# A change to a kernel

A Trainium2 kernel in raw Bass. Each change is traced through the code before it is run; then its result is given, and at the end why.

## The inputs

From the reference program:

~~~python
kernel_name = 'mk_decoder_postln_d2_seqx_r4_27cb67'
~~~

The reference program's inputs, by name, type and shape:

~~~text
x: float32 [2, 1024, 256]
ctx_1024: float32 [2, 77, 256]
mask_BxS2_ik0: int32 [2, 77]
mask_Bx1x1xS2_ff1: float32 [2, 1, 1, 77]
L0_attn_W_in: float32 [256, 256]
L0_attn_W_router: float32 [4, 256]
L0_attn_W_kv: float32 [256, 256]
L0_attn_W_beta: float32 [128, 256]
L0_attn_b_beta: float32 [4, 32]
L0_attn_W_q: float32 [32, 256]
L0_attn_W_out: float32 [256, 32]
L0_xattn_Wq: float32 [256, 256]
L0_xattn_bq: float32 [256]
L0_xattn_Wk: float32 [256, 256]
L0_xattn_bk: float32 [256]
L0_xattn_Wv: float32 [256, 256]
L0_xattn_bv: float32 [256]
L0_xattn_Wo: float32 [256, 256]
L0_xattn_bo: float32 [256]
L0_ffn_proj: float32 [256, 16]
L0_ffn_C1: float32 [16, 128]
L0_ffn_Win1: float32 [257, 128]
L0_ffn_Wout1: float32 [1024, 128]
L0_ffn_C2: float32 [16, 128]
L0_ffn_Win2: float32 [1025, 128]
L0_ffn_Wout2: float32 [256, 128]
L1_attn_W_qkv: float32 [256, 3072]
L1_attn_W_out: float32 [1024, 256]
L1_xattn_wq: float32 [256, 256]
L1_xattn_bq: float32 [256]
L1_xattn_wk: float32 [256, 256]
L1_xattn_bk: float32 [256]
L1_xattn_wv: float32 [256, 256]
L1_xattn_bv: float32 [256]
L1_xattn_wo: float32 [256, 256]
L1_xattn_bo: float32 [256]
L1_ffn_w_gate: float32 [704, 256]
L1_ffn_w_up: float32 [704, 256]
L1_ffn_w_down: float32 [256, 704]
~~~

## The kernel

This version passes the check below. Parts that the changes do not touch are left out, as marked.

~~~python
import concourse.bass as bass
from concourse import mybir
from contextlib import ExitStack
F32 = mybir.dt.float32
BF16 = mybir.dt.bfloat16
I32 = mybir.dt.int32
ALU = mybir.AluOpType
ACT = mybir.ActivationFunctionType
AX = mybir.AxisListType
P = 128
B, T, D = 2, 1024, 256
KT = D // P
NB, NS = 4, 32
GT = 256
NG = T // GT
GN = B * GT
# ... lines 17 to 19 left out
GCH = GT // CH
# ... lines 21 to 40 left out
def wait_apart(eng, passed, sem, value):
    value = eng.compute_val(value)
    eng.wait_ge(*passed)
    eng.wait_ge(sem, value)
class Links:
# ... lines 46 to 57 left out
class Room:
# ... lines 59 to 61 left out
    def sb(self, name, shape, dt=F32):
        return self.ctx.enter_context(self.nc.sbuf_tensor(f"{self.stage}_{name}", shape, dt))
    def ps(self, name, shape):
        return self.ctx.enter_context(self.nc.psum_tensor(f"{self.stage}_{name}", shape, F32))
    def sem(self, name):
        self.sems.append(self.ctx.enter_context(self.nc.semaphore(f"{self.stage}_{name}")))
# ... lines 68 to 110 left out
class StepsIn:
    STORED = 16 * (1 + B * NB + 1)
    PER_LOAD = 16 * (NB + 1)
    def __init__(self, room, k_rows, coef_rows):
# ... lines 115 to 117 left out
        self.gate = room.sb("gate", [P, 2, GT, B])
        self.loaded = [room.sem("in_loaded0"), room.sem("in_loaded1")]
        self.stored = [room.sem("rows_stored0"), room.sem("rows_stored1")]
    def load(self, sp, c):
        h = c % 2
        for n in range(NB):
            sp.dma_start(self.keys[n * NS:(n + 1) * NS, h, :, :, :].rearrange("p b s j -> p b (s j)"),
                         self.k_rows[n, :, bass.ts(c, CH), :].rearrange("b s j -> b (s j)").partition_broadcast(NS))\
              .then_inc(self.loaded[h], 16)
        sp.dma_start(self.cbuf[:, h, :, :, :].rearrange("p k b s -> p (k b s)"), self.coef_rows[c, :, :]).then_inc(self.loaded[h], 16)
def project(nc, ident, shift, corner, qmask, xT, w_inT, w_krT, w_q4T, w_vT, w_betaT, b_beta, k_rows, coef_rows, gate_rows,
            w_last, qbd, steps_in):
    NKR = P + NB
    with ExitStack() as ctx:
# ... lines 132 to 135 left out
        xin, xp = sb("xin", [P, KT, B, GT]), sb("xp", [P, KT, GN])
        ebeta, inv = sb("ebeta", [P, GN]), sb("inv", [P, GN])
        coef2, krow2, gate2 = steps_in.coef, steps_in.krow, steps_in.gate
        wsh = sb("wsh", [P, B, GT + 1])
# ... lines 140 to 150 left out
        loaded, x_loaded, stored = sem("loaded"), sem("x_loaded"), steps_in.stored
# ... lines 152 to 163 left out
        def _(sp):
# ... lines 165 to 167 left out
            def load(g):
                for k in range(KT):
                    sp.dma_start(xin[:, k, :, :], xT[k * P:(k + 1) * P, :, bass.ts(g, GT)]).then_inc(x_loaded, 16)
            def store(g):
                done = stored[g % 2]
                sp.wait_ge(rows_ready, g + 1)
                for b in range(B):
                    for n in range(NB):
                        sp.dma_start(k_rows[n, b, bass.ts(g, GT), :].rearrange("(j p) c -> p j c", p=P),
                                     krow2[:, g % 2, 2 * b:2 * b + 2, n, :]).then_inc(done, 16)
                sp.wait_ge(gate_ready, g + 1)
                sp.dma_start(gate_rows[:, bass.ts(g, GT), :], gate2[:, g % 2, :, :]).then_inc(done, 16)
                sp.wait_ge(feat_ready, g + 1)
                sp.dma_start(coef_rows[bass.ts(g, GCH), :, :].rearrange("c p f -> p c f"),
                             coef2[:, g % 2, :, :, :, :].rearrange("p c k b s -> p c (k b s)")).then_inc(done, 16)
            load(0)
            for g in range(NG):
                if g < NG - 1:
                    sp.wait_ge(in_ready, g + 1)
                    load(g + 1)
                if g == 2:
                    sp.wait_ge(stored[0], steps_in.STORED)
                    for c in range(2):
                        steps_in.load(sp, c)
                store(g)
        @block.tensor
        def _(pe):
# ... lines 195 to 204 left out
            for g in range(NG):
                pe.wait_ge(xp_ready, (g + 1) * KT)
                for w, to, ready in ((wbeta, 3, beta_ready), (wv, 2, v_ready)):
# ... lines 208 to 211 left out
                    mm.then_inc(ready, 1)
# ... lines 213 to 222 left out
                if g < NG - 1:
# ... lines 224 to 237 left out
        def _(act):
# ... lines 239 to 245 left out
            for g in range(NG):
# ... lines 247 to 255 left out
                if g < NG - 1:
                    take_in(g + 1)
                act.wait_ge(spread, g + 1)
                if g >= 2:
                    act.wait_ge(stored[g % 2], steps_in.STORED)
# ... lines 261 to 263 left out
        def _(dve):
# ... lines 265 to 276 left out
            for g in range(NG):
# ... lines 278 to 286 left out
                for b in range(B):
                    ins = dve.tensor_tensor(
                        qbd[:, g * GN:(g + 1) * GN].rearrange("p (t s b) -> p t s b", s=2, b=B)[:, :, :, b],
                        bank[0][:, b * GT:(b + 1) * GT].rearrange("p (t s) -> p t s", s=2),
                        bcast(qmask[:, :].rearrange("p (s b) -> p s b", b=B)[:, :, b], 1, GT // 2), ALU.mult)
# ... lines 292 to 323 left out
                if g >= 2:
                    dve.wait_ge(stored[g % 2], steps_in.STORED)
# ... lines 326 to 343 left out
                link(dve.tensor_copy(wsh[:, :, 1:GT + 1], bank[6][:, :].rearrange("p (b t) -> p b t", b=B)))
                link(dve.tensor_copy(steps(WPREV), wsh[:, :, 0:GT].rearrange("p b (c s) -> p b c s", c=GCH)))
                link(dve.tensor_copy(wsh[:, :, 0], wsh[:, :, GT]))
                dve.tensor_copy(w_last[:, :], wsh[:, :, GT]).then_inc(feat_ready, 1)
                link.close()
def in_turns(*chains):
    chains = list(chains)
    while chains:
        chains = [c for c in chains if next(c, chains) is not chains]
class Chain:
    TILES = GT // P
# ... lines 355 to 362 left out
CTILES = Chain.TILES
class ChainLinks(Links):
# ... lines 365 to 373 left out
class Norm:
    LINKS = 3
    def __init__(self, ch, name, src, x, y_ready, half, free=None, bank=3):
        self.ch, self.src, self.x, self.y_ready, self.half, self.free, self.bank = ch, src, x, y_ready, half, free, bank
        self.stats = ch.sb(name + "_stats", [P, CTILES, 6])
        self.mv, self.rstd, self.var = ch.sb(name + "_mv", [P, CTILES, 2]), ch.sb(name + "_rstd", [P, CTILES]), ch.sb(name + "_var", [P, CTILES])
        self.var_ready, self.rstd_ready, self.ready, self.links = (
            ch.sem(name + "_var_ready"), ch.sem(name + "_rstd_ready"), ch.sem(name + "_ready"), ch.sem(name + "_links"))
    def dve(self, dve, g):
        link = ChainLinks(dve, self.links, self.LINKS, g)
        if self.free:
            yield
            dve.wait_ge(self.free, g * 16 + 16)
        yield
        dve.wait_ge(self.y_ready, g + 1)
        for j in range(CTILES):
            ins = dve.tensor_tensor(self.x[:, j, :], self.src[:, j, :], self.ch.y(j, self.bank), ALU.add)
        yield from link(ins)
        for j in range(CTILES):
            ins = dve.bn_stats(self.stats[:, j, :], self.x[:, j, :])
        yield from link(ins, (self.y_ready, 1))
        for j in range(CTILES):
            ins = dve.bn_aggr(self.mv[:, j, :], self.stats[:, j, :])
        yield from link(ins)
        dve.tensor_scalar(self.var[:, :], self.mv[:, :, 1], LN_EPS, None, ALU.add).then_inc(self.var_ready, 1)
        yield
        dve.wait_ge(self.rstd_ready, g + 1)
        for j in range(CTILES):
            ins = dve.tensor_scalar(self.x[:, j, :], self.x[:, j, :], self.mv[:, j, 0:1], self.rstd[:, j:j + 1],
                                    ALU.subtract, ALU.mult)
        ins.then_inc(self.ready, 1)
        link.close()
    def pool(self, pool, g):
        yield
        pool.wait_ge(self.var_ready, g + 1)
        pool.tensor_tensor(self.rstd[:, :], self.var[:, :], self.half[:, 0:CTILES], ALU.pow).then_inc(self.rstd_ready, 1)
class Flip:
    def __init__(self, ch, name, x, x_ready, xT, ident, stride=0):
        self.ch, self.x, self.x_ready, self.xT, self.ident, self.stride = ch, x, x_ready, xT, ident, stride
        self.flipped, self.ready = ch.sem(name + "_flipped"), ch.sem(name + "_ready")
    def pe(self, pe, g):
        yield
        pe.wait_ge(self.x_ready, g + 1)
        for k in range(KT):
            for j in range(CTILES):
                mm = pe.transpose(self.ch.banks[2][:, k * GT + j * P:k * GT + (j + 1) * P], self.x[:, j, k * P:(k + 1) * P], self.ident[:, :])
        mm.then_inc(self.flipped, 1)
    def act(self, act, g):
        yield
        act.wait_ge(self.flipped, g + 1)
        to = self.xT[:, :, bass.ts(g, GT)] if self.stride else self.xT[:, :, :]
        act.activation(to, self.ch.banks[2][:, :].rearrange("p (k t) -> p k t", k=KT), ACT.Copy).then_inc(self.ready, 1)
class ContextWeights:
    LOADS = 16 * 11
    def __init__(self, room, name, keep_masked, banks, ident, ones, blockmask, headmask):
# ... lines 429 to 436 left out
        self.bias3, self.onesb = sb("bias3", [P, B, S2], BF16), sb("onesb", [P, GT], BF16)
# ... lines 438 to 445 left out
    def load(self, sp, wq, wk, wv, wo, bq, bk, bv, bo, ctxT, mask):
        for i, w in enumerate((wq, wk, wv, wo)):
            sp.dma_start(self.w[:, i, :, :], w.rearrange("(k p) c -> p k c", p=P)).then_inc(self.loaded, 16)
        for i, b in enumerate((bq, bk)):
            sp.dma_start(self.bqk[:, i, :], b).then_inc(self.loaded, 16)
        for i, b in enumerate((bv, bo)):
            sp.dma_start(self.bvo[:, i, :], b.rearrange("(o c) -> o c", o=1)).then_inc(self.loaded, 16)
        for k in range(KT):
            sp.dma_start(self.ctxT[:, k, :, :], ctxT[k * P:(k + 1) * P, :, :]).then_inc(self.loaded, 16)
        to = self.mask[:, :, :].bitcast(I32) if not self.keep_masked else self.mask[:, :, :]
        sp.dma_start(to, mask.partition_broadcast(P)).then_inc(self.loaded, 16)
# ... lines 457 to 511 left out
class CrossAttention:
    BANK_HEADS = ((0, 6), (6, 12), (12, 16))
    def __init__(self, ch, w):
        self.ch, self.w = ch, w
        sb, sem = (lambda n, s, dt=F32: ch.sb("xa_" + n, s, dt)), (lambda n: ch.sem("xa_" + n))
        self.q, self.qb, self.prob = sb("q", [P, KT, GT]), sb("qb", [P, KT, GT], BF16), sb("prob", [S2, KT, QUADS, 2, GT])
        self.top, self.wide_top, self.topT = sb("top", [P, CTILES, H]), sb("wide_top", [P, CTILES, P]), sb("topT", [P, GT])
        self.rden, self.aT = sb("rden", [P, KT, GT]), sb("aT", [P, KT, GT])
# ... lines 520 to 523 left out
    def pe(self, pe, g, xT, x_flipped):
# ... lines 525 to 527 left out
        for f in range(KT):
            for k in range(KT):
                mm = pe.matmul(banks[3][:, f * GT:(f + 1) * GT], w.w[:, 0, k, f * P:(f + 1) * P], xT[:, k, :], start=(k == 0), stop=(k == KT - 1))
# ... lines 531 to 551 left out
        for f in range(KT):
# ... lines 553 to 557 left out
            for e in range(2):
                for c in range(QUADS):
                    rows = slice(c * QUAD, c * QUAD + 3)
                    pe.matmul(banks[c][0:S2, e * GT:(e + 1) * GT], w.bias3[rows, b, :], w.onesb[rows, :], start=True, stop=False)
                for c in range(QUADS):
                    rows = slice(c * QUAD, (c + 1) * QUAD)
                    pe.matmul(banks[c][0:S2, e * GT:(e + 1) * GT], w.keys[rows, f, b, e, :], self.q[rows, f, :], start=False, stop=False)
                for c in range(QUADS):
                    rows = slice(c * QUAD, (c + 1) * QUAD)
                    mm = pe.matmul(banks[c][0:S2, e * GT:(e + 1) * GT], w.minus[rows, 2 * f + e, :], self.topT[rows, :], start=False, stop=True)
# ... lines 568 to 570 left out
        for f in range(KT):
            for bank, of in ((0, lambda c, e: w.vals[:, f, b, c, e, :]), (1, lambda c, e: w.headmask[0:S2, e, 0:QUAD])):
                for e in range(2):
                    for c in range(QUADS):
                        mm = pe.matmul(banks[bank][c * QUAD:(c + 1) * QUAD, f * GT:(f + 1) * GT], of(c, e), self.prob[:, f, c, e, :],
# ... lines 576 to 584 left out
    def act(self, act, g):
        w, banks = self.w, self.ch.banks
        yield
        act.wait_ge(self.q_made, g + 1)
        for to in (self.qb, self.q):
            for f in range(KT):
                ins = act.activation(to[:, f, :], banks[3][:, f * GT:(f + 1) * GT], ACT.Identity, bias=w.bqk[:, 0, f:f + 1])
        ins.then_inc(self.q_ready, 1)
        yield
        act.wait_ge(self.top_made, g + 1)
        act.activation(self.topT[:, :], banks[3][:, 0:GT], ACT.Copy).then_inc(self.topT_ready, 1)
        for f in range(KT):
            yield
            act.wait_ge(self.s_ready, g * KT + (f + 1))
            for c in range(QUADS):
                act.activation(self.prob[:, f, c, :, :].rearrange("s e t -> s (e t)"), banks[c][0:S2, :], ACT.Exp, scale=HD ** -0.5)\
                   .then_inc(self.p_ready, 1)
    LINKS = 1 + 1
    def dve(self, dve, g):
        link = ChainLinks(dve, self.links, self.LINKS, g)
        banks = self.ch.banks
        for j in range(CTILES):
            yield
            dve.wait_ge(self.r_ready, g * CTILES + (j + 1))
            for bank, (h0, h1) in zip(banks, self.BANK_HEADS):
                ins = dve.tensor_reduce(self.top[:, j, h0:h1], bank[:, 0:(h1 - h0) * S2].rearrange("p (h s) -> p h s", h=h1 - h0), AX.X, ALU.max)
            if j < CTILES - 1:
                ins.then_inc(self.r_taken, 1)
            else:
                yield from link(ins)
        for j in range(CTILES):
            ins = dve.tensor_copy(self.wide_top[:, j, :].rearrange("p (c r) -> p c r", c=QUADS)[:, :, 0:2 * KT].rearrange("p c (f e) -> p f c e", f=KT),
                                  self.top[:, j, :].rearrange("p (f c e) -> p f c e", f=KT, c=QUADS))
        ins.then_inc(self.top_ready, 1)
        yield
        dve.wait_ge(self.a_made, g + 1)
        yield from link(dve.reciprocal(self.rden[:, :, :].rearrange("p f t -> p (f t)"), banks[1][:, :]))
        dve.tensor_tensor(self.aT[:, :, :].rearrange("p f t -> p (f t)"), banks[0][:, :], self.rden[:, :, :].rearrange("p f t -> p (f t)"), ALU.mult)\
           .then_inc(self.a_ready, 1)
        link.close()
class EntmaxWeights:
# ... lines 626 to 634 left out
    def load(self, sp, proj, c1, win1, wout1T, c2, win2, wout2T):
        def go(to, src):
            sp.dma_start(to, src).then_inc(self.loaded, 16)
        go(self.proj[:, :, :], proj.rearrange("(k p) c -> p k c", p=P))
        go(self.c[:, 0, :], c1)
        go(self.c[:, 1, :], c2)
        go(self.w1[:, :, :], win1[0:D, :].rearrange("(k p) c -> p k c", p=P))
        go(self.b1[:, :], win1[D:D + 1, :].rearrange("o r -> r o"))
        go(self.o1[:, :], wout1T)
        go(self.w2[:, :, :], win2[0:O1, :].rearrange("(k p) c -> p k c", p=P))
        go(self.b2[:, :], win2[O1:O1 + 1, :].rearrange("o r -> r o"))
        go(self.o2[:, :], wout2T)
# ... lines 647 to 654 left out
class Beside:
    def __init__(self, *parts):
        self.parts, self.at = list(parts), None
    def until(self, step):
        while self.parts:
            base, part = self.parts[0]
            if self.at is None:
                self.at = base + next(part)
            if self.at > step:
                return
            slot = next(part, None)
            self.at = None if slot is None else base + slot
            if slot is None:
                self.parts.pop(0)
class StepLinks:
# ... lines 670 to 676 left out
class StepNorm:
    def __init__(self, room, name, x, y, y_ready, half):
# ... lines 679 to 681 left out
        self.var_ready, self.rstd_ready, self.low_ready, self.ready = (
            room.sem(name + "_var_ready"), room.sem(name + "_rstd_ready"), room.sem(name + "_low_ready"), room.sem(name + "_ready"))
    def dve(self, dve, i, link, at):
        yield at
        dve.wait_ge(self.y_ready, i + 1)
        dve.bn_stats(self.stats[:, 0, :], self.y[0])
        yield at + 0.5
        ins = dve.bn_stats(self.stats[:, 1, :], self.y[1])
        yield from link(ins, at + 1)
        dve.bn_aggr(self.mv[:, 0, :], self.stats[:, 0, :])
        yield at + 1.5
        ins = dve.bn_aggr(self.mv[:, 1, :], self.stats[:, 1, :])
        yield from link(ins, at + 2)
        dve.tensor_scalar(self.var[:, :], self.mv[:, :, 1], LN_EPS, None, ALU.add).then_inc(self.var_ready, 1)
        yield at + 4
        dve.wait_ge(self.rstd_ready, i + 1)
        dve.scalar_tensor_tensor(self.low[:, :], self.mv[:, :, 0], -1.0, self.rstd[:, :], ALU.mult, ALU.mult).then_inc(self.low_ready, 1)
    def pool(self, pool, i):
        pool.wait_ge(self.var_ready, i + 1)
        pool.tensor_tensor(self.rstd[:, :], self.var[:, :], self.half[:, 0:B], ALU.pow).then_inc(self.rstd_ready, 1)
    def act(self, act, i, at):
        yield at
        act.wait_ge(self.low_ready, i + 1)
        act.activation(self.x[:, 0, :], self.y[0], ACT.Identity, bias=self.low[:, 0:1], scale=self.rstd[:, 0:1])
        yield at + 1
        act.activation(self.x[:, 1, :], self.y[1], ACT.Identity, bias=self.low[:, 1:2], scale=self.rstd[:, 1:2]).then_inc(self.ready, 1)
class StepLayer:
# ... lines 709 to 711 left out
    def __init__(self, room, banks, acc, context, experts, ident, half, root, wout, xT_all, read_summed):
# ... lines 713 to 727 left out
        self.x_loaded, self.gate_loaded, self.stored = sem("x_loaded"), sem("gate_loaded"), sem("stored")
# ... lines 729 to 745 left out
        self.norm1 = StepNorm(room, "st_norm1", self.x, [k[0][:, 0:D], k[1][:, 0:D]], self.y1_ready, half)
        self.norm2 = StepNorm(room, "st_norm2", self.x, [k[0][:, 0:D], k[1][:, 0:D]], self.y2_ready, half)
        self.norm3 = StepNorm(room, "st_norm3", self.x, [k[2][:, 0:D], k[3][:, 0:D]], self.y3_ready, half)
    def turn(self, pe, i, norm, bank, at):
        yield at
        pe.wait_ge(norm.ready, i + 1)
# ... lines 752 to 755 left out
    def scores(self, pe, f):
        w, banks = self.w, self.banks
        for e in range(2):
            for j in range(B):
                part = slice(j * P, (j + 1) * P)
# ... lines 761 to 764 left out
                for c in range(QUADS):
                    rows = slice(c * QUAD, (c + 1) * QUAD)
                    pe.matmul(banks[c][0:S2, (e * B + j) * P:(e * B + j + 1) * P], w.keys[rows, f, j, e, :], self.q[rows, f, part],
                              start=False, stop=False)
                for c in range(QUADS):
                    rows = slice(c * QUAD, (c + 1) * QUAD)
                    mm = pe.matmul(banks[c][0:S2, (e * B + j) * P:(e * B + j + 1) * P], w.minus[rows, 2 * f + e, :], self.topT[rows, part],
# ... lines 772 to 785 left out
    def pe(self, pe, i):
        w, ff, banks, y = self.w, self.f, self.banks, self.norm1.y
# ... lines 788 to 794 left out
        yield from self.turn(pe, i, self.norm1, banks[3], self.TURN1)
# ... lines 796 to 835 left out
        for j in range(B):
            pe.matmul(self.norm2.y[j], w.ones[0:1, 0:P], w.bvo[:, 1, :], start=True, stop=False)
            pe.matmul(self.norm2.y[j], self.ident[:, :], self.x[:, j, :], start=False, stop=False)
        for f in range(KT):
            yield (self.OUT - 3, self.OUT)[f]
            pe.wait_ge(self.a_ready, KT * i + f + 1)
            for j in range(B):
                mm = pe.matmul(self.norm2.y[j], self.aT[:, f, j * P:(j + 1) * P], w.w[:, 3, f, :], start=False, stop=(f == KT - 1))
        mm.then_inc(self.y2_ready, 1)
        yield from self.turn(pe, i, self.norm2, banks[2], self.TURN2)
        yield self.GATE
        pe.wait_ge(self.xT_ready, 2 * i + 2)
        for j in range(B):
            for k in range(KT):
                pe.matmul(banks[3][:, j * E16:(j + 1) * E16], self.xT[:, k, j * P:(j + 1) * P], ff.proj[:, k, :], start=(k == 0), stop=(k == KT - 1))
        for k in range(KT):
            mm = pe.matmul(banks[4][:, 0:2 * P], ff.w1[:, k, :], self.xT[:, k, :], start=(k == 0), stop=(k == KT - 1))
# ... lines 853 to 860 left out
        for n in range(2):
            mm = pe.matmul(banks[n][:, 0:2 * P], ff.c[:, n, :], self.eT[:, :], start=True, stop=True)
        mm.then_inc(self.g_made, 1)
        for n in range(4):
# ... lines 865 to 871 left out
            for m in range(2):
                mm = pe.matmul(self.h_banks[n][:, m * 2 * P:(m + 1) * 2 * P], ff.o1[:, (2 * n + m) * P:(2 * n + m + 1) * P], self.zT[:, 0, :],
                               start=True, stop=True)
            mm.then_inc(self.h_made, 1)
        for n in range(4):
            yield self.H + 4.5 + n
            pe.wait_ge(self.h_ready, 4 * i + n + 1)
            for o in (2 * n, 2 * n + 1):
                mm = pe.matmul(banks[0][:, 0:2 * P], ff.w2[:, o, :], self.hT[:, o, :], start=(o == 0), stop=(o == ff.OT - 1))
        mm.then_inc(self.z2_made, 1)
        for j in range(B):
            pe.matmul(self.norm3.y[j], self.ident[:, :], self.x[:, j, :], start=True, stop=False)
        yield self.Z1 + 1
        pe.wait_ge(self.z1_ready, i + 1)
        for j in range(B):
            mm = pe.matmul(self.norm3.y[j], self.zT[:, 1, j * P:(j + 1) * P], ff.o2[:, :], start=False, stop=True)
        mm.then_inc(self.y3_ready, 1)
        yield from self.turn(pe, i, self.norm3, banks[4], self.TURN3)
    def act(self, act, i):
        w, ff, banks = self.w, self.f, self.banks
# ... lines 892 to 897 left out
        if i > 0:
            act.wait_ge(self.stored, 16 * i)
        yield from self.norm1.act(act, i, self.READ1 + 5)
# ... lines 901 to 903 left out
        for n, (to, ready) in enumerate(((self.qb, self.qb_ready), (self.q, self.q_ready))):
# ... lines 905 to 909 left out
            ins.then_inc(ready, 1)
# ... lines 911 to 920 left out
        yield from self.norm2.act(act, i, self.READ2 + 5.5)
# ... lines 922 to 926 left out
        act.activation(self.zb[:, :], banks[4][:, 0:2 * P], ACT.Identity, bias=ff.b1[:, :]).then_inc(self.zb_ready, 1)
# ... lines 928 to 937 left out
        yield from self.norm3.act(act, i, self.READ3 + 5)
# ... lines 939 to 942 left out
    def pool(self, pool, i):
        self.norm1.pool(pool, i)
        self.norm2.pool(pool, i)
        pool.wait_ge(self.ss_ready, i + 1)
        pool.tensor_tensor(self.erstd[:, :], self.evar[:, :], self.half[:, 0:B], ALU.pow).then_inc(self.rs_ready, 1)
        pool.wait_ge(self.d_ready, i + 1)
        pool.tensor_tensor(self.sq[:, :, :], self.delta[:, :, :], self.root[:, :, :], ALU.pow).then_inc(self.root_ready, 1)
        self.norm3.pool(pool, i)
    def dve(self, dve, i, link):
        ff, banks = self.f, self.banks
# ... lines 953 to 961 left out
        yield from self.norm1.dve(dve, i, link, self.READ1)
        for j in range(B):
            for n, (bank, (h0, h1)) in enumerate(zip(self.rough_banks[j], CrossAttention.BANK_HEADS)):
# ... lines 965 to 974 left out
        for f in range(KT):
            at = (self.RDEN0, self.RDEN1)[f]
            for n in range(4):
# ... lines 978 to 980 left out
                part = slice(n * P // 2, (n + 1) * P // 2)
                ins = dve.reciprocal(self.rden[:, f, part], banks[4 - f][:, 2 * P:4 * P][:, part])
            yield from link(ins, at + 2)
            dve.tensor_tensor(self.aT[:, f, :], banks[4 - f][:, 0:2 * P], self.rden[:, f, :], ALU.mult).then_inc(self.a_ready, 1)
        yield from self.norm2.dve(dve, i, link, self.READ2)
        at = self.SORT
# ... lines 987 to 1022 left out
        ins = dve.tensor_tensor_scan(sums[:, :, :, :].rearrange("p n j e -> p (n j e)"), ff.runs[:, :],
                                     zs[:, :, :, :].rearrange("p n j e -> p (n j e)"), 0.0, ALU.mult, ALU.add)
        yield from link(ins, at + 10)
        ins = dve.tensor_tensor(sums[:, :, :, :].rearrange("p n j e -> p (n j) e"), sums[:, :, :, :].rearrange("p n j e -> p (n j) e"),
                                bcast(ff.rk[:, :], 1, 2 * B), ALU.mult)
# ... lines 1028 to 1033 left out
        ins = dve.tensor_tensor(delta, delta, bcast(ff.rk[:, :], 1, B), ALU.add)
# ... lines 1035 to 1044 left out
        ins = dve.tensor_tensor(self.hit[:, :, :], bcast(ff.kk[:, :], 1, B), bcast(self.st[:, :], 2, E16), ALU.is_equal)
# ... lines 1046 to 1062 left out
        dve.scalar_tensor_tensor(self.zT[:, 1, :], banks[0][:, 0:2 * P], ff.b2[:, :], self.g[:, :], ALU.add, ALU.mult).then_inc(self.z1_ready, 1)
        yield from self.norm3.dve(dve, i, link, self.READ3)
def mix_layer(nc, ident, ones, blockmask, headmask, steps_in, gate_rows, qbd, w_last, x_in, w_outT, xattn_w, ctxT, mask, ffn_w,
# ... lines 1066 to 1069 left out
    with ExitStack() as ctx:
        room = Room(nc, ctx, "mix")
        sb, sem = room.sb, room.sem
        keys, cbuf, in_loaded = steps_in.keys, steps_in.cbuf, steps_in.loaded
# ... lines 1074 to 1080 left out
        out = room.ps("out", [P, 512])
        flip, acc = out[:, 0:2 * P], out[:, 2 * P:2 * P + ROUND * B]
        banks = [room.ps(f"bank{i}", [P, 512]) for i in range(5)]
        keys_ready, flipped, flat_ready, read_summed = sem("keys_ready"), sem("flipped"), sem("flat_ready"), sem("read_summed")
        zeroed, w_loaded, pair_loaded = sem("zeroed"), sem("w_loaded"), sem("pair_loaded")
        c_ready = [sem(f"c_ready{b}") for b in range(B)]
        kept = [sem(f"kept{b}") for b in range(B)]
        gap_ready = [sem(f"gap_ready{b}") for b in range(B)]
        state_ready = [sem(f"state_ready{b}") for b in range(B)]
        pre_ready = [sem(f"pre_ready{b}") for b in range(B)]
        context = ContextWeights(room, "xa", False, banks, ident, ones, blockmask, headmask)
        context.setup_room(room)
        experts = EntmaxWeights(room, "ff")
        layer = StepLayer(room, banks, acc, context, experts, ident, half, root, wout, xT_all, read_summed)
        ctx.callback(room.clear_sems)
        block = ctx.enter_context(nc.Block())
        PER_LOAD = steps_in.PER_LOAD
        @block.sync
        def _(sp):
            def load_gate(i):
                sp.dma_start(layer.gate[:, :, :], gate_rows[:, bass.ts(i, ROUND), :]).then_inc(layer.gate_loaded, 16)
            def load_x(i):
                sp.dma_start(layer.xin[:, :, :], x_in[:, bass.ts(i, ROUND), :].rearrange("b p c -> p b c")).then_inc(layer.x_loaded, 16)
# ... lines 1104 to 1111 stand in the diff
                sp.dma_start(wout[n * NS:(n + 1) * NS, :], w_outT).then_inc(w_loaded, 16)
# ... lines 1113 to 1118 stand in the diff
                steps_in.load(sp, c + 2)
                i, at = c // PER, c % PER
                if at == 0 and i >= 2:
                    store(i - 2)
                if at == 3 and i >= 1:
                    sp.wait_ge(layer.mixed, i)
                    load_gate(i)
                    sp.wait_ge(layer.y1_ready, i)
                    load_x(i)
            store(NI - 2)
            store(NI - 1)
            sp.wait_ge(layer.stored, 16 * NI)
            sp.wait_ge(pair_loaded, 16)
        @block.vector
        def _(dve):
            dve.memset(state[:, 1, :, :, :], 0.0).then_inc(zeroed, 1)
            dve.memset(cand[:, :, :, :], 0.0).then_inc(zeroed, 1)
            dve.memset(gap[:, :], 0.0)
            dve.memset(half[:, :], -0.5)
            dve.memset(root[:, :, :], 0.5)
            dve.memset(layer.wide_top[:, :, :], 0.0)
            dve.wait_ge(zeroed, 2)
            for b in range(B):
# ... lines 1142 to 1159 left out
            def set_up(link):
                yield 30
                for n, ins in enumerate(context.setup_dve_steps(dve)):
# ... lines 1163 to 1226 left out
        def _(pe):
            def turn_states(c, part):
                if part == 0:
# ... lines 1230 to 1233 left out
                if c + part > 0:
                    pe.wait_ge(flat_ready, c * FLIPS + 2 * part)
                for i in range(2):
                    n = 4 * part + 2 * i
# ... lines 1238 to 1245 left out
            def set_up():
# ... lines 1247 to 1250 left out
                pe.wait_ge(w_loaded, 16 * NB)
# ... lines 1252 to 1260 left out
            for part in range(4):
                turn_states(NCH - 1, part)
            read_out(NCH - 1)
            beside.until(2 * T)
def self_attention(nc, ident, ones, xT, w, w_qkv, aT_rows):
    NQ = T // P
    HALF = T // 2
# ... lines 1268 to 1273 left out
    PIECE = HALF // 4
    with ExitStack() as ctx:
# ... lines 1276 to 1287 left out
        stored = [sem("stored0"), sem("stored1")]
# ... lines 1289 to 1293 left out
        class Fills:
# ... lines 1295 to 1303 left out
        class Ahead(Fills):
# ... lines 1305 to 1309 left out
        def each_pair(eng, pair):
            for b in range(B):
                pair(b, b, b == 0, False)
            with eng.Fori(1, PAIRS - 1, 1) as h:
# ... lines 1314 to 1318 left out
        def _(sp):
            def load(h, columns, loaded):
                sp.dma_start(w[:, :, columns], w_qkv[h, :, columns].rearrange("(k p) c -> p k c", p=P) if isinstance(h, int) else
                             w_qkv[bass.ds(h, 1), :, columns].rearrange("o (k p) c -> p (o k) c", p=P)).then_inc(loaded, 16)
            def store(h, n, b, hf):
                wait_apart(sp, (setup, 1), normed, n * 2 + (hf + 1))
                sp.dma_start(aT_rows[bass.ts(h, P), b, hf * HALF:(hf + 1) * HALF], aT[:, hf, :]).then_inc(stored[hf], 16)
            def stores(h, n, b, first, last):
                fills = Fills(n, first, last)
                more = b == 0 and not (isinstance(h, int) and h == PAIRS - 1)
                if more:
                    wait_apart(sp, (setup, 1), made, fills.after("Q1"))
                    load(h + 1, slice(0, 2 * P), qk_loaded)
                store(h, n, b, 0)
                if more:
                    wait_apart(sp, (setup, 1), made, fills.after("V1"))
                    load(h + 1, slice(2 * P, 3 * P), v_loaded)
                store(h, n, b, 1)
            for b in range(B):
                stores(0, b, b, b == 0, False)
            with sp.Fori(1, PAIRS - 1, 1) as h:
# ... lines 1340 to 1343 left out
            for hf in range(2):
                sp.wait_ge(stored[hf], 16 * N)
# ... lines 1346 to 1485 left out
        def _(act):
            def take(fills, name, b, bank=misc[:, :]):
# ... lines 1488 to 1492 left out
                else:
                    c, part = int(name[0] == "K"), slice(half * HALF, (half + 1) * HALF)
                    act.activation(qkb[:, b, c, part], bank, ACT.Copy)
                    act.activation(qk[:, b, c, part], bank, ACT.Copy).then_inc(taken, 1)
# ... lines 1497 to 1540 left out
        def _(pool):
# ... lines 1542 to 1548 left out
            def norm(hp, n, hf):
                pool.wait_ge(inverted, hp * 4 + 4)
                pool.wait_ge(o_copied, hp + 1)
                wait(pool, stored[hf], n * 16)
# ... lines 1553 to 1569 left out
        def _(dve):
# ... lines 1571 to 1584 left out
            def invert(hp, made_at, i):
# ... lines 1586 to 1588 left out
                part = slice(i * PIECE, (i + 1) * PIECE)
                dve.reciprocal(rden[:, part], den[:, part]).then_inc(inverted, 1)
# ... lines 1591 to 1622 left out
class Fp4Weights:
# ... lines 1624 to 1632 left out
    def setup_room(self, room):
# ... lines 1634 to 1638 left out
        self.work = QuantiseRoom(room.sb, "ff", self.FT * D)
    def load(self, sp, w_gate, w_up, w_down):
        whole = (self.FT - 1) * P
        for i, w in enumerate((w_gate, w_up)):
            sp.dma_start(self.rows[:, i, 0:self.FT - 1, :], w[0:whole, :].rearrange("(r p) c -> p r c", p=P)).then_inc(self.loaded, 16)
            sp.dma_start(self.rows[0:FI - whole, i, self.FT - 1, :], w[whole:FI, :]).then_inc(self.loaded, 16)
        sp.dma_start(self.rowsd[:, :, :], w_down.rearrange("(k p) c -> p k c", p=P)).then_inc(self.loaded, 16)
    def setup_dve(self, dve):
# ... lines 1647 to 1649 left out
        for n, rows in enumerate((self.rows[:, 0, :, :], self.rows[:, 1, :, :], self.rowsd[:, :, :])):
# ... lines 1651 to 1687 left out
class QuantiseRoom:
# ... lines 1689 to 1701 left out
    yield dve.tensor_reduce(amax, src, AX.X, ALU.max, apply_absolute_value=True), False
# ... lines 1703 to 1710 left out
class Fp4FFN:
# ... lines 1712 to 1714 left out
    def __init__(self, ch, w):
        self.ch, self.w = ch, w
        sb, sem = (lambda n, s: ch.sb("ff_" + n, s)), (lambda n: ch.sem("ff_" + n))
        self.xq, self.xqT = sb("xq", [P, CTILES, D]), sb("xqT", [P, KT, GT])
# ... lines 1719 to 1724 left out
    def pe(self, pe, g):
# ... lines 1726 to 1728 left out
        for k in range(KT):
            for j in range(CTILES):
                mm = pe.transpose(banks[2][:, k * GT + j * P:k * GT + (j + 1) * P], self.xq[:, j, k * P:(k + 1) * P], w.ident[:, :])
# ... lines 1732 to 1744 left out
        for j in range(CTILES):
            for part in range(2):
                yield
                if part == 0:
                    pe.wait_ge(self.hq_ready, g * CTILES + (j + 1))
                if j + part > 0:
                    pe.wait_ge(self.hT_ready, g * (2 * CTILES) + (2 * j + part))
                for r in range(3):
                    c0 = (3 * part + r) * P
# ... lines 1754 to 1763 left out
    def act(self, act, g):
        banks = self.ch.banks
        yield
        act.wait_ge(self.x_flipped, g + 1)
        act.activation(self.xqT[:, :, :].rearrange("p k t -> p (k t)"), banks[2][:, :], ACT.Copy).then_inc(self.xT_ready, 1)
        for j in range(CTILES):
            yield
            act.wait_ge(self.gu_ready, g * CTILES + (j + 1))
            act.activation(self.gate[:, 0:self.SPLIT], banks[0][:, :], ACT.Silu)
            act.activation(self.gate[:, self.SPLIT:FI], banks[1][:, 0:self.REST], ACT.Silu).then_inc(self.gate_ready, 1)
        for j in range(CTILES):
            for part in range(2):
                yield
                act.wait_ge(self.h_flipped, g * (2 * CTILES) + (2 * j + part + 1))
                whole = 3 - part
                ins = act.activation(self.hqT[:, j, 3 * part:3 * part + whole, :].rearrange("p r t -> p (r t)"), banks[3][:, 0:whole * P], ACT.Copy)
                if part == 1:
                    ins = act.activation(self.hqT[0:FI % P, j, 5, :], banks[3][0:FI % P, 2 * P:3 * P], ACT.Copy)
                ins.then_inc(self.hT_ready, 1)
    LINKS = Fp4Weights.QLINKS * (1 + CTILES)
    def dve(self, dve, g, x, x_ready):
        link = ChainLinks(dve, self.links, self.LINKS, g)
        banks = self.ch.banks
        yield
        dve.wait_ge(x_ready, g + 1)
        for ins, last in quantise(dve, self.work, self.xq[:, :, :], x[:, :, :]):
            if last:
                ins.then_inc(self.xq_ready, 1)
            else:
                yield from link(ins)
        for j in range(CTILES):
            yield
            dve.wait_ge(self.gate_ready, g * CTILES + (j + 1))
            up = self.SPLIT - self.REST
            dve.tensor_tensor(self.h[:, 0:up], self.gate[:, 0:up], banks[1][:, self.REST:self.SPLIT], ALU.mult)
            dve.tensor_tensor(self.h[:, up:FI], self.gate[:, up:FI], banks[2][:, 0:FI - up], ALU.mult).then_inc(self.h_ready, 1)
            yield
            dve.wait_ge(self.h_ready, g * CTILES + (j + 1))
            if j > 0:
                dve.wait_ge(self.h_flipped, g * (2 * CTILES) + 2 * j)
            for ins, last in quantise(dve, self.work, self.hq[:, :], self.h[:, :]):
                if last:
                    ins.then_inc(self.hq_ready, 1)
                else:
                    yield from link(ins)
        link.close()
def prepare(nc, context, fp4, xattn_w, ctxT, mask, ffn_w):
    with ExitStack() as ctx:
        room = Room(nc, ctx, "prep")
        context.setup_room(room)
        fp4.setup_room(room)
        block = ctx.enter_context(nc.Block())
        @block.sync
        def _(sp):
            fp4.load(sp, *ffn_w)
            context.load(sp, *xattn_w, ctxT, mask)
        @block.tensor
        def _(pe):
            context.setup_pe(pe)
            fp4.setup_pe(pe)
        @block.scalar
        def _(act):
            context.setup_act(act)
            fp4.setup_act(act)
        @block.vector
# ... lines 1829 to 1834 stand in the diff
        room = Room(nc, ctx, "two")
        banks = [room.ps(f"bank{i}", [P, 512]) for i in range(8)]
        half, wo, w_loaded = room.sb("half", [P, CTILES]), room.sb("wo", [P, CT, D]), room.sem("w_loaded")
        context = ContextWeights(room, "xa", True, banks[0:4], ident, ones, blockmask, headmask)
        fp4 = Fp4Weights(room, "ff", banks[4:8], ident)
        prepare(nc, context, fp4, xattn_w, ctxT, mask, ffn_w)
        class Sublayers:
            def __init__(self, b):
                self.ch = ch = Chain(room, b, banks[4 * b:4 * b + 4])
                self.xin, self.x, self.xT = ch.sb("xin", [P, CTILES, D]), ch.sb("x", [P, CTILES, D]), ch.sb("xT", [P, KT, GT])
                self.aT = ch.sb("aT", [P, CT, GT])
                self.in_loaded, self.a_loaded, self.y_ready, self.stored = (
                    ch.sem("in_loaded"), ch.sem("a_loaded"), ch.sem("y_ready"), ch.sem("stored"))
                self.norm1 = Norm(ch, "norm1", self.xin, self.x, self.y_ready, half, self.stored, bank=0)
                self.flip1 = Flip(ch, "flip1", self.x, self.norm1.ready, self.xT, ident)
                self.xa = CrossAttention(ch, context)
                self.norm2 = Norm(ch, "norm2", self.x, self.x, self.xa.y_ready, half)
                self.ff = Fp4FFN(ch, fp4)
                self.norm3 = Norm(ch, "norm3", self.x, self.x, self.ff.y_ready, half)
            def pe(self, pe, g):
                yield
                pe.wait_ge(self.a_loaded, g * 16 + 16)
                for j in range(CTILES):
                    for c in range(CT):
                        mm = pe.matmul(self.ch.y(j, 0), self.aT[:, c, j * P:(j + 1) * P], wo[:, c, :], start=(c == 0), stop=(c == CT - 1))
# ... lines 1860 to 1877 stand in the diff
        chains = [Sublayers(b) for b in range(B)]
        block = ctx.enter_context(nc.Block())
        @block.sync
        def _(sp):
            def load(g, c):
                sp.dma_start(c.xin[:, :, :], x_rows[c.ch.b, bass.ts(g, GT), :].rearrange("(j p) c -> p j c", p=P)).then_inc(c.in_loaded, 16)
                sp.dma_start(c.aT[:, :, :], aT_rows[:, c.ch.b, bass.ts(g, GT)].rearrange("(c p) t -> p c t", p=P)).then_inc(c.a_loaded, 16)
# ... lines 1885 to 1915 stand in the diff
            for c in chains:
# ... lines 1917 to 1924 stand in the diff
        room = Room(nc, ctx, "all")
        ident, ones = room.sb("ident", [P, P]), room.sb("ones", [P, P])
        blockmask, headmask = room.sb("blockmask", [P, HF]), room.sb("headmask", [P, HF, P])
        keep_ctx = ExitStack()
        keep = Room(nc, keep_ctx, "keep")
        xT_all, w_pair = keep.sb("xT", [P, KT, B, T]), keep.sb("w_pair", [P, KT, 3 * P])
        mixer_ctx = ExitStack()
        mixer = Room(nc, mixer_ctx, "mixer")
        w_last = mixer.sb("w_last", [P, B])
        shift, corner, qmask = mixer.sb("shift", [P, P]), mixer.sb("corner", [P, P]), mixer.sb("qmask", [P, 4])
        qbd = mixer.sb("qbd", [P, T * B])
        def scratch(name, *shape):
            return nc.dram_tensor(name, shape, F32, kind="Internal").ap()
        k_rows = scratch("k_rows", NB, B, T, KROW)
        coef_rows, gate_rows = scratch("coef_rows", NCH, P, NCOEF * B * CH), scratch("gate_rows", P, T, B)
        x_rows, aT_rows = scratch("x_rows", B, T, D), scratch("aT_rows", AH * AD, B, T)
        steps_in = StepsIn(mixer, k_rows, coef_rows)
        mixer_ctx.callback(mixer.clear_sems)
        constants(nc, ident, ones, blockmask, headmask, shift, corner, qmask)
        project(nc, ident, shift, corner, qmask, a["xT"], a["w_inT"], a["w_krT"], a["w_q4T"], a["w_vT"], a["w_betaT"], a["b_beta"],
                k_rows, coef_rows, gate_rows, w_last, qbd, steps_in)
        mix_layer(nc, ident, ones, blockmask, headmask, steps_in, gate_rows, qbd, w_last, a["x"], a["w_outT"],
                  [a["x0_w" + c] for c in "qkvo"] + [a["x0_b" + c] for c in "qkvo"], a["ctxT"], a["mask0"],
# ... lines 1948 to 1954 left out
def layout(v):
# ... lines 1956 to 1958 left out
    one, two = "L0_xattn_", "L1_xattn_"
# ... lines 1960 to 1968 left out
    for i, c in enumerate("qkvo"):
        lay["x0_w" + c], lay["x0_b" + c] = v[one + "W" + c].T, v[one + "b" + c]
        lay["x1_w" + c], lay["x1_b" + c] = v[two + "w" + c], v[two + "b" + c]
# ... lines 1972 to 1979 left out
def kernel(**inputs):
# ... lines 1981 to 1989 left out
    outs = [nc.dram_tensor(f"out_{i}", s, F32, kind="ExternalOutput").ap() for i, s in enumerate(OUTS)]
# ... lines 1991 to 1994 left out
~~~

## The check

Each version is built for the chip and then run in the instruction-level simulator with its race detector on. The run must end, and the outputs must be finite and agree with the reference within bounds. A version can fail by a data race, a semaphore race, a deadlock, NaN or inf, wrong values, a read of memory that it has not written, or a refusal by the build. The simulator fills memory that was never written with NaN and refuses most reads of bytes that still belong to an earlier tile. The race detector takes semaphore waits and drains, with what follows from them, as order. Queue order serves between TensorE's matmuls and transposes, except in the row-tile case below; on another engine it does not order a compute instruction's write after an earlier compute instruction's read, whatever the distance. It also counts as data races, when nothing orders them, two engines on one PSUM bank and 32-partition quadrant, reads included; two matmuls from different row tiles of one tiling mode into one bank and quadrant; and two Pool instructions in which different Q7 cores both read or both write the same 16 partitions, the cores being counted from each operand's start partition. A wait on an engine's compute instruction covers its earlier compute instructions. Most reads of SBUF or PSUM bytes last written under another tensor's name are refused, padding included.

## Change 1, to the kernel above

~~~diff
--- before.py
+++ after.py
@@ -1104,8 +1104,6 @@
             def store(i):
                 sp.wait_ge(layer.norm3.ready, i + 1)
                 sp.dma_start(x_rows[:, bass.ts(i, ROUND), :].rearrange("b p c -> p b c"), layer.x[:, :, :]).then_inc(layer.stored, 16)
-            for n in range(2):
-                sp.wait_ge(steps_in.stored[n], steps_in.STORED * NG // 2)
             context.load(sp, *xattn_w, ctxT, mask)
             experts.load(sp, *ffn_w)
             for n in range(NB):
@@ -1113,6 +1111,8 @@
             sp.dma_start(w_pair[:, :, :], w_qkv[0, :, :].rearrange("(k p) c -> p k c", p=P)).then_inc(pair_loaded, 16)
             load_gate(0)
             load_x(0)
+            for n in range(2):
+                sp.wait_ge(steps_in.stored[n], steps_in.STORED * NG // 2)
             for c in range(NCH - 2):
                 for b in range(B):
                     sp.wait_ge(c_ready[b], (c + 1) * CH + 1)
@@ -1829,6 +1829,25 @@
         def _(dve):
             fp4.setup_dve(dve)
             context.setup_dve(dve)
+def in_time(*parts):
+    parts = [(iter(times), part) for times, part in parts]
+    due = []
+    for n, (times, part) in enumerate(parts):
+        next(part)
+        due.append((next(times), n))
+    while due:
+        at, n = min(due)
+        due.remove((at, n))
+        times, part = parts[n]
+        if next(part, parts) is not parts:
+            due.append((next(times), n))
+class PhaseTimes:
+    PE = (0, 8.5, 13, 17, 20, 25, 26.5, 33, 39, 47), (8, 10.5, 18, 26, 28, 36, 38, 40)
+    ACT = (12, 15, 25.5, 30, 36), (9.5, 16, 24, 27.5, 29.5, 37.5, 39.5)
+    POOL = (9.5,), (2.5, 50)
+    DVE = ((-1, -1, 7, 8, 8.8, 9.1, 10.4, 19, 22, 24.4, 43, 46.5),
+           (0, 0.9, 1.7, 2, 3.4, *(4.2 + 0.6 * k for k in range(9)), 17, *(18 + 0.8 * k for k in range(9)),
+            25.5, *(26.5 + 0.8 * k for k in range(9)), 47.5, 48.4, 49.2, 49.5, 51))
 def second_layer(nc, ident, ones, blockmask, headmask, x_rows, aT_rows, w_o, xattn_w, ctxT, mask, ffn_w, out):
     CT = AH * AD // P
     with ExitStack() as ctx:
@@ -1860,18 +1879,20 @@
                 mm.then_inc(self.y_ready, 1)
                 yield from self.flip1.pe(pe, g)
                 yield from self.xa.pe(pe, g, self.xT, self.flip1.ready)
-                yield from self.ff.pe(pe, g)
             def act(self, act, g):
-                for part in (self.flip1, self.xa, self.ff):
+                for part in (self.flip1, self.xa):
                     yield from part.act(act, g)
             def pool(self, pool, g):
-                for part in (self.norm1, self.norm2, self.norm3):
-                    yield from part.pool(pool, g)
+                yield from self.norm1.pool(pool, g)
             def dve(self, dve, g):
                 yield
                 dve.wait_ge(self.in_loaded, g * 16 + 16)
                 yield from self.norm1.dve(dve, g)
                 yield from self.xa.dve(dve, g)
+            def ff_pool(self, pool, g):
+                for part in (self.norm2, self.norm3):
+                    yield from part.pool(pool, g)
+            def ff_dve(self, dve, g):
                 yield from self.norm2.dve(dve, g)
                 yield from self.ff.dve(dve, g, self.x, self.norm2.ready)
                 yield from self.norm3.dve(dve, g)
@@ -1885,31 +1906,40 @@
             sp.dma_start(wo[:, :, :], w_o.rearrange("(k p) c -> p k c", p=P)).then_inc(w_loaded, 16)
             for c in chains:
                 load(0, c)
-            def store(g):
+            def store(g, c):
+                sp.wait_ge(c.norm3.ready, g + 1)
+                sp.dma_start(out[c.ch.b, bass.ts(g, GT), :].rearrange("(j p) c -> p j c", p=P), c.x[:, :, :]).then_inc(c.stored, 16)
+            for g in range(NG):
                 for c in chains:
-                    wait_apart(sp, (w_loaded, 16), c.norm3.ready, g + 1)
-                    sp.dma_start(out[c.ch.b, bass.ts(g, GT), :].rearrange("(j p) c -> p j c", p=P), c.x[:, :, :]).then_inc(c.stored, 16)
-            with sp.Fori(0, NG - 1, 1) as g:
-                for c in chains:
-                    wait_apart(sp, (w_loaded, 16), c.norm1.ready, g + 1)
-                    load(g + 1, c)
-                store(g)
-            store(NG - 1)
+                    if g < NG - 1:
+                        sp.wait_ge(c.norm1.ready, g + 1)
+                        load(g + 1, c)
+                    if c is chains[1] and g > 0:
+                        store(g - 1, chains[1])
+                    if c is chains[1]:
+                        store(g, chains[0])
+            store(NG - 1, chains[1])
             for c in chains:
                 sp.wait_ge(c.stored, 16 * (NG + 1))
+        def phases():
+            one, two = chains
+            yield (one, 0), None
+            for g in range(NG):
+                yield (two, g), (one, g)
+                yield (one, g + 1) if g + 1 < NG else None, (two, g)
         @block.tensor
         def _(pe):
             pe.wait_ge(w_loaded, 16)
-            with pe.Fori(0, NG, 1) as g:
-                in_turns(*(c.pe(pe, g) for c in chains))
+            for x, f in phases():
+                in_time(*([(PhaseTimes.PE[0], x[0].pe(pe, x[1]))] if x else []), *([(PhaseTimes.PE[1], f[0].ff.pe(pe, f[1]))] if f else []))
         @block.scalar
         def _(act):
-            with act.Fori(0, NG, 1) as g:
-                in_turns(*(c.act(act, g) for c in chains))
+            for x, f in phases():
+                in_time(*([(PhaseTimes.ACT[0], x[0].act(act, x[1]))] if x else []), *([(PhaseTimes.ACT[1], f[0].ff.act(act, f[1]))] if f else []))
         @block.gpsimd
         def _(pool):
-            with pool.Fori(0, NG, 1) as g:
-                in_turns(*(c.pool(pool, g) for c in chains))
+            for x, f in phases():
+                in_time(*([(PhaseTimes.POOL[0], x[0].pool(pool, x[1]))] if x else []), *([(PhaseTimes.POOL[1], f[0].ff_pool(pool, f[1]))] if f else []))
         @block.vector
         def _(dve):
             dve.memset(half[:, :], -0.5)
@@ -1917,8 +1947,8 @@
                 dve.memset(c.xa.wide_top[:, :, :], 0.0)
             for c in chains:
                 dve.memset(c.x[:, 0, 0:1], 0.0).then_inc(c.stored, 16)
-            with dve.Fori(0, NG, 1) as g:
-                in_turns(*(c.dve(dve, g) for c in chains))
+            for x, f in phases():
+                in_time(*([(PhaseTimes.DVE[0], x[0].dve(dve, x[1]))] if x else []), *([(PhaseTimes.DVE[1], f[0].ff_dve(dve, f[1]))] if f else []))
 OUTS = [(B, T, D)]
 def program(nc, a, outs):
     with ExitStack() as ctx:
~~~

### Trace

1. The diff, hunk by hunk.
 - Hunk 1, `mix_layer` sync: the wait on `steps_in.stored[0..1]` moves from before `context.load` to after `load_x(0)`. It touches the DRAM tensors `gate_rows`, `k_rows`, `coef_rows` and the SBUF buffers of the mix room.
 - Hunk 2, new host code: `in_time` and `PhaseTimes`, which set the issue order on PE, ACT, Pool and DVE.
 - Hunk 3, `Sublayers`: the feed-forward part is split off `pe` and `act`; norm2 and norm3 move to `ff_pool` and `ff_dve`.
 - Hunk 4, sync of `second_layer`: the `Fori` becomes a Python loop, and `store(g, c)` takes one chain. It touches `norm1.ready`, `norm3.ready`, `stored`, `xin`, `aT`, `x`, `out`.
 - Hunk 5, `phases()` and three engine bodies (PE, ACT, Pool): each `Fori` becomes an unrolled phase list.
 - Hunk 6, DVE body: the same replacement.

2. Hunk 1: which early DMA reads what `project` stored? `load_gate(0)` reads `gate_rows[:, bass.ts(0, ROUND), :]`. `out` is one bank of 512, with `flip` on 0:256 and `acc` on 256:256+ROUND*B, so ROUND is at most 128 with B = 2. Those rows lie in group 0 (GT = 256). The same queue executed `sp.wait_ge(stored[0], steps_in.STORED)` at g == 2 in `project`. STORED = 16*(1+8+1) = 160, and store(2) had not been issued then, so only group 0's increments could meet it. By the Trainium skill's DMA page, the full count means the data has landed. The pending group 3 stores write other rows. The other early loads read kernel inputs.

3. Does an early load overwrite the source of a pending store? The stores read `krow2`, `gate2`, `coef2`, taken from `steps_in`, which `project` receives from outside its own room; `gate` is made there with `room.sb("gate", ...)`. Lines 115 to 117, which make the other two, are left out, but nothing printed places them in the freed room. The loads of `k_rows` and `coef_rows` in the main loop still follow the moved wait. This hunk closes.

4. Hunk 2: can `next(times)` run dry? One time is used per yield.
 - ACT attention: flip 1, q 1, top 1, two f = 5, and the list has 5. ACT feed-forward: 1 + 2 + 4 = 7, and the list has 7.
 - Pool: 1 and 2, lists 1 and 2.
 - DVE attention: in_loaded 1, free 1, y_ready 1, three links, rstd 1, then two j, one link, a_made 1, one link = 12, if a link yields once. The list has 12.
 - DVE feed-forward: 5 + (1 + Q) + 2*(2 + Q) + 5 = 16 + 3Q. The list has 5 + 9 + 1 + 9 + 1 + 9 + 5 = 39, so Q = 8 fits. `quantise` is mostly left out.
 - PE yields are partly left out; nothing printed contradicts 10 and 8.

5. Hunk 3 and the PSUM banks: do the overlapped parts collide? Each phase but the first and the last pairs attention of one chain with feed-forward of the other. `Chain(room, b, banks[4 * b:4 * b + 4])` gives them disjoint banks 0-3 and 4-7. Within one chain each engine still issues attention g, feed-forward g, attention g+1. At attention g+1, PE rewrites bank 0 after it has waited on `hq_ready` of feed-forward g, which follows the DVE product, which waited on ACT's Silu. No new collision appears.

6. Do the times put a consumer before its producer? For attention: y on PE at 0, add on DVE at 7, var at 9.1, Pool at 9.5, scaling at 10.4. A flip at PE 8.5 precedes the scaling at 10.4 by time, so PE blocks there. With feed-forward on PE at 8 and 10.5, PE's flip wait needs DVE's scaling at 10.4, which stands behind DVE feed-forward segments up to 10.2, the quantise steps. Those need norm2's `rstd` (Pool 2.5, DVE 3.4) and `x_ready`, which need no PE segment after 8.5. No cycle shows on the compute queues in this stretch.

7. Hunk 4: the sync loop, by hand, NG = 1024/256 = 4. Initially `c.stored` of each chain gets 16 from the memset `.then_inc(c.stored, 16)`, and nothing else but `store` raises it.
 - g = 0, chain one: wait `norm1.ready` >= 1, load(1). Chain two: wait `norm1.ready` >= 1, load(1); `g > 0` is false; then `store(0, chains[0])`. Chain one's `stored` becomes 32. Chain two's stays 16.
 - g = 1, chain one: wait `norm1.ready` >= 2. Its norm1 at g = 1 needs `stored` >= 32, which store(0, one) gives. It proceeds.
 - g = 1, chain two: first `sp.wait_ge(c.norm1.ready, g + 1)`, that is >= 2; only afterwards `store(g - 1, chains[1])`, that is store(0, two).

8. Can chain two's `norm1.ready` reach 2 before store(0, two)? `self.norm1 = Norm(ch, "norm1", self.xin, self.x, self.y_ready, half, self.stored, bank=0)` makes `free` the `stored` semaphore. `Norm.dve` runs `dve.wait_ge(self.free, g * 16 + 16)` before the add that writes `x`; at g = 1 that is 32. `ins.then_inc(self.ready, 1)` comes later in the same DVE queue, once per g. So `ready` = 2 needs `stored` >= 32, while chain two's `stored` is 16 until store(0, two) completes. That store stands behind the wait for `ready` >= 2 on the sync queue. Sync waits for DVE and DVE waits for sync.

9. Does another line open the cycle? The old loop waited on both chains' norm1 at g and then stored g for both, so at g = 1 both stores of g = 0 were already out. In the new one the `if g < NG - 1` guard spares only g = 3. At g = 1 the wait is issued. The final `16 * (NG + 1)` counts agree with the memset plus four stores, so no extra increment is hidden.

10. Weighing. The early gate read closes on the wait in `project`, and the time lists agree as far as printed. The cycle of steps 7 and 8 does not depend on timing: at the second group of chain two, sync and DVE must block for ever. The forecast is a hang, ahead of any wrong output.

Verdict before the run: it deadlocks (chance of passing: 3 in 100).

### Result

The version deadlocked.

~~~text
DeadlockException: Deadlock detected!
simulate(): machine quiescent with 64 timeline(s) still parked — deadlock:
  core 0 I-29406: parked on SemWait { wait: SyncWait { sync_type: semaphore, id: 107, ant_name: Some("two_norm1_ready1"), wait_mode: sem_ge_imm, wait_value: Some(2), wait_reg: None }, receive_overhead_ns: 0 }
  core 0 I-29957: parked on SemWait { wait: SyncWait { sync_type: semaphore, id: 128, ant_name: Some("two_ff_xq_ready0"), wait_mode: sem_ge_imm, wait_value: Some(2), wait_reg: None }, receive_overhead_ns: 29 }
  core 0 I-31009: parked on SemWait { wait: SyncWait { sync_type: semaphore, id: 127, ant_name: Some("two_ff_x_flipped0"), wait_mode: sem_ge_imm, wait_value: Some(2), wait_reg: None }, receive_overhead_ns: 8 }
~~~

## Trying a fix

Steps 7 and 8 found it: `two_norm1_ready1` parked at 2 is sync's wait before chain two's `store(0)`. `two_ff_xq_ready0` and `two_ff_x_flipped0`, also at 2, fit chain one's feed-forward behind the blocked DVE. That store must precede the wait.

~~~diff
--- before.py
+++ after.py
@@ -1912,9 +1912,9 @@
             for g in range(NG):
                 for c in chains:
+                    if c is chains[1] and g > 0:
+                        store(g - 1, chains[1])
                     if g < NG - 1:
                         sp.wait_ge(c.norm1.ready, g + 1)
                         load(g + 1, c)
-                    if c is chains[1] and g > 0:
-                        store(g - 1, chains[1])
                     if c is chains[1]:
                         store(g, chains[0])
~~~

Chain two's `store(g - 1)` now waits for its `norm3.ready` of the previous group, which comes a phase before the norm1 that needs `stored`, and no longer stands behind chain two's `norm1.ready` wait of the same trip. Counts stay at the memset plus four stores, and no buffer grows. Chain one's store already precedes its next norm1 wait. The remaining risk is a race or a second cycle in phases never reached before, among parts left out; the printed waits show none. Chance of passing: 88 in 100.

The patched version passed the check.

The pass confirms that moving chain two's store ahead of its wait ends the deadlock; the patched version was not run on a chip. The patch cures the fault and gives up no printed part of the change. It adds no needless order: from g = 1 on, chain two's norm1 needs that store anyway, so its next load could not have gone earlier. No run tested the moved wait, the time lists or the phases alone.

## Why change 1 failed

A wait must not stand, on its own queue, before the DMA on which its producer depends. The rule comes from the code: `free` is the chain's `stored`. Before the change, each trip of the loop issued both chains' stores before the next trip's norm1 waits. The Trainium skill's page on debugging hangs names unsatisfiable semaphore waits as a cause of kernel hangs, so a chip would hang too (not run).

The trace in hindsight. The forecast was right. Steps 7 and 8 decided it, and both hold.

Two numbers are false. Step 4 says "16 + 3Q"; 5 + (1 + Q) + 2*(2 + Q) + 5 is 15 + 3Q, and only that gives 39 with Q = 8. Step 6 says "feed-forward segments up to 10.2"; the nine times `4.2 + 0.6 * k` end at 9.0, and the next is 17. Neither affects the finding. Step 2 names only group 3's stores as pending; the printed waits leave group 2's open too, and those also write other rows than `load_gate(0)` reads.

Steps 3 and 4 leaned on left-out lines (StepsIn's buffers, PE yields, `quantise`). The pass of the patched version settles, for the simulator, the doubts about the moved wait, the time lists and the overlapped banks, whose lines the patch leaves alone; it settles them together, not one by one.

To carry over. When loads and stores of interleaved chains are reordered on one DMA queue, check for each wait whether its producer needs a store that the same queue issues later, starting at the first trip that needs a real store rather than the priming increment.
